# RWKV-style block: chunked linear attention with a block-quantised gated feed-forward

A Trainium2 kernel in raw Bass, and a series of changes to it. Each change is traced through the code, then its result is given.

The kernel walks a sequence of 1024 tokens in eight chunks of 128 for four batches, and `front` overlaps the mixing of one step with the tail of the step before it. The tensor engine does the transposes, projections and level matmuls into four PSUM tensors; ScalarE evicts and applies the table functions, while VectorE and Pool share the elementwise work, with VectorE quantising in blocks of 16 and Pool subtracting the rounding constant and scaling back. Within a chunk, seven levels double the block length, and after each level VectorE and Pool multiply parts of `rr` and `kk` by decay factors from `dt`. In step 0 the feed-forward weights in `raw` are also quantised in six pieces, using `hv`/`hmg` and `xv`/`xmg` in turn as scratch, and are then transposed. Order between engines comes from hand-written semaphores, most of them counted per step by `through` and `before`.

## The inputs

The reference program's inputs, by name, type and shape:

~~~text
L0_attn_x: float32 [4, 1024, 256]
L0_attn_miu_x: float32 [1, 1, 256]
L0_attn_lambda_: float32 [5, 1, 1, 256]
L0_attn_A_lora: float32 [256, 160]
L0_attn_B_lora: float32 [5, 32, 256]
L0_attn_td_miu: float32 [1, 1, 256]
L0_attn_td_A: float32 [256, 64]
L0_attn_td_B: float32 [64, 256]
L0_attn_u: float32 [4, 64]
L0_attn_Wr: float32 [256, 256]
L0_attn_Wk: float32 [256, 256]
L0_attn_Wv: float32 [256, 256]
L0_attn_Wg: float32 [256, 256]
L0_attn_Wo: float32 [256, 256]
L0_attn_gn_gamma: float32 [256]
L0_attn_gn_beta: float32 [256]
L0_ffn_w_gate: float32 [704, 256]
L0_ffn_w_up: float32 [704, 256]
L0_ffn_w_down: float32 [256, 704]
~~~

## The kernel

This version passes the check below. Parts that the changes do not touch are left out, as marked.

~~~python
from contextlib import ExitStack
import concourse.bass as bass
from concourse import mybir
F32 = mybir.dt.float32
I32 = mybir.dt.int32
U32 = mybir.dt.uint32
ALU = mybir.AluOpType
ACT = mybir.ActivationFunctionType
AX = mybir.AxisListType
P = 128
B, T, C = 4, 1024, 256
L = 128
CHUNKS = T // L
HALVES = C // P
HS = 64
H = C // HS
UNITS = B * H
N = B * L
R_LORA, TD_R, MIXES = 32, 64, 5
I = 704
BLOCK = 16
HI = I // 2
NB = HI // BLOCK
MASKED = 5
KT = -(-I // P)
REST = I - (KT - 1) * P
PIECE = I
PIECES = 3 * C * I // P // PIECE
GU_TILES = 2 * I // P
LEVELS = [1 << n for n in range(7)]
W_MIX, K_MIX, V_MIX, R_MIX, G_MIX = range(MIXES)
LN_EPS = 1e-5
GN_EPS = 1e-5 * H
MAGIC = 1.5 * 2.0 ** 22
BELOW = 1.0 - 2.0 ** -24
EXPONENT = 0x7F800000
MIU_X, LAMBDA, TD_MIU, U_BONUS, GAMMA, BETA = 0, 2, 12, 14, 16, 18
VECS = 20
HBS = HALVES * B
DT_AT = {m: 2 * HBS * L - 2 * HBS * L // m for m in LEVELS + [L]}
MASK_AT = {m: L - L // m for m in LEVELS}
class Count:
    def __init__(self):
        self.n, self.base, self.per_step, self.step = 0, 0, 0, 0
    def next_step(self, step):
        if isinstance(step, int) and step == 1:
            self.base = self.n
        else:
            self.per_step = self.per_step or self.n
        self.n, self.step = 0, step - 1
    def one(self):
        self.n += 1
        return 1
    def total(self):
        return self.step * self.per_step + (self.base + self.n)
def through(step, n=1):
    return step * n + n
def before(step, n=1):
    return step * n
def later(step):
    return not isinstance(step, int) or step > 0
def bcast(ap, n):
    shape = list(ap.shape) + [n]
    return ap.unsqueeze(len(ap.shape)).broadcast_to(shape)
def build(nc, x, vecs, w_lora, b_lora, td_a, td_b, w_proj, w_gu, w_dn, ident, masks, head_ones, out):
    with ExitStack() as ctx:
        def sb(name, shape, dt=F32):
            return ctx.enter_context(nc.sbuf_tensor(name, shape, dt))
# ... lines 69 to 98 left out
        ee = sb("ee", [P, HALVES, N])
        dt = sb("dt", [P, 2 * HBS * L])
        kk = sb("kk", [P, HBS, L])
        rr = sb("rr", [P, HBS, 2, L])
        vv = sb("vv", [P, B, C])
        gg = sb("gg", [P, HALVES, N])
        rk = sb("rk", [P, HBS, L])
        bon = sb("bon", [P, B, H])
        att = sb("att", [P, UNITS, L])
        ktok = sb("ktok", [P, HALVES * B, P])
        state = sb("state", [P, HALVES * B, HS])
        vb = sb("vb", [P, B, C])
        yy = sb("yy", [P, B, C])
        gnst = sb("gnst", [P, UNITS, 6])
        gns = sb("gns", [P, 5, UNITS])
        zz = sb("zz", [P, HALVES, N])
        sg = sb("sg", [P, 2, HI])
        hm = sb("hm", [P, HI])
        hv = sb("hv", [P, 2, HI])
        hmg = sb("hmg", [P, 2, HI])
        hsc = sb("hsc", [P, 2, 2, NB])
        hx = sb("hx", [P, 2, I])
        hxt = sb("hxt", [P, KT, P])
        fo = sb("fo", [P, B, C])
        ot = sb("ot", [P, B, C])
        pair = [ctx.enter_context(nc.psum_tensor(f"pair{n}", [P, 1024], F32)) for n in range(2)]
        ft = ctx.enter_context(nc.psum_tensor("ft", [P, 1024], F32))
        gu = ctx.enter_context(nc.psum_tensor("gu", [P, 1024], F32))
        dn = ft[:, 768:1024]
        def sem(name):
            return ctx.enter_context(nc.semaphore(name))
        s_const, s_raw = sem("s_const"), sem("s_raw")
        s_xl, s_store = sem("s_xl"), sem("s_store")
        s_txn, s_txq, s_lora, s_miu, s_tda, s_wmm = sem("s_txn"), sem("s_txq"), sem("s_lora"), sem("s_miu"), sem("s_tda"), sem("s_wmm")
        s_kmm, s_vmm, s_rmm, s_gmm, s_bonmm = sem("s_kmm"), sem("s_vmm"), sem("s_rmm"), sem("s_gmm"), sem("s_bonmm")
        s_lev, s_tk, s_ymm, s_kv, s_tyn, s_omm = sem("s_lev"), sem("s_tk"), sem("s_ymm"), sem("s_kv"), sem("s_tyn"), sem("s_omm")
        s_gu, s_trh, s_dn, s_wt = sem("s_gu"), sem("s_trh"), sem("s_dn"), sem("s_wt")
        s_res, s_xnt, s_lh, s_xqt, s_tdh, s_dec = sem("s_res"), sem("s_xnt"), sem("s_lh"), sem("s_xqt"), sem("s_tdh"), sem("s_dec")
        s_k, s_v, s_r, s_g, s_ktok, s_z0 = sem("s_k"), sem("s_v"), sem("s_r"), sem("s_g"), sem("s_ktok"), sem("s_z0")
        s_sg, s_hxt, s_wev, s_keep = sem("s_sg"), sem("s_hxt"), sem("s_wev"), sem("s_keep")
        s_init, s_lnvar, s_xn, s_xm, s_mix, s_tree = sem("s_init"), sem("s_lnvar"), sem("s_xn"), sem("s_xm"), sem("s_mix"), sem("s_tree")
        s_bon, s_rup, s_msk, s_y, s_gnvar, s_state = sem("s_bon"), sem("s_rup"), sem("s_msk"), sem("s_y"), sem("s_gnvar"), sem("s_state")
        s_z, s_xqn, s_att, s_hm, s_hqn, s_fo, s_wq = sem("s_z"), sem("s_xqn"), sem("s_att"), sem("s_hm"), sem("s_hqn"), sem("s_fo"), sem("s_wq")
        s_clear, s_pinit, s_dx, s_xx, s_rk, s_kup, s_vb = sem("s_clear"), sem("s_pinit"), sem("s_dx"), sem("s_xx"), sem("s_rk"), sem("s_kup"), sem("s_vb")
        s_lnr, s_yn, s_xq, s_hx, s_wsc = sem("s_lnr"), sem("s_yn"), sem("s_xq"), sem("s_hx"), sem("s_wsc")
        dve_own, act_own, pool_own = sem("dve_own"), sem("act_own"), sem("pool_own")
        dve_did, act_did, pool_did = Count(), Count(), Count()
        x_v = x.rearrange("b (c t) k -> c t b k", t=L)
        out_v = out.rearrange("b (c t) k -> c t b k", t=L)
        CONST_LOADS = 11
        weight_groups = []
        for j0 in range(0, GU_TILES, 4):
            tiles = [(j * C + h * P, P) for j in range(j0, min(j0 + 4, GU_TILES)) for h in range(HALVES)]
            weight_groups.append((-(-(tiles[-1][0] + P) // PIECE), tiles))
        for t0 in range(0, KT, 4):
            tiles = [(4 * PIECE + j * I + t * P, min(P, I - t * P)) for t in range(t0, min(t0 + 4, KT)) for j in range(HALVES)]
            weight_groups.append((PIECES, tiles))
        block = ctx.enter_context(nc.Block())
        @block.sync
        def _(sp):
            def load(step):
                if later(step):
                    sp.wait_ge(s_res, before(step))
                    sp.wait_ge(s_xn, before(step))
                sp.dma_start(xl[:], x_v[step]).then_inc(s_xl, 16)
            def store(step):
                sp.wait_ge(s_att, through(step))
                sp.wait_ge(s_fo, through(step, 4))
                sp.dma_start(out_v[step], ot[:]).then_inc(s_store, 16)
            load(0)
            sp.wait_ge(s_clear, 1)
            sp.dma_start(vec[:], vecs).then_inc(s_const, 16)
            sp.dma_start(ident_sb[:], ident).then_inc(s_const, 16)
            sp.dma_start(walora[:, :, 0:MIXES * R_LORA], w_lora.rearrange("(h p) c -> p h c", p=P)).then_inc(s_const, 16)
            for f in range(4):
                sp.dma_start(wblora[R_LORA * f:R_LORA * (f + 1), f, :], b_lora[f]).then_inc(s_const, 16)
            sp.dma_start(wblora[0:R_LORA, 4, :], b_lora[4]).then_inc(s_const, 16)
            sp.dma_start(wtda[:, :, 0:TD_R], td_a.rearrange("(h p) c -> p h c", p=P)).then_inc(s_const, 16)
            sp.dma_start(wtdb[0:TD_R, :], td_b).then_inc(s_const, 16)
            sp.dma_start(wproj[:].rearrange("p w h c -> p (w h) c"), w_proj.rearrange("(w p) c -> p w c", p=P)).then_inc(s_const, 16)
            sp.dma_start(raw[:, 0:4 * PIECE].rearrange("p (j c) -> p j c", c=C), w_gu.rearrange("(j p) c -> p j c", p=P)).then_inc(s_raw, 16)
            sp.dma_start(raw[:, 4 * PIECE:6 * PIECE].rearrange("p (j c) -> p j c", c=I), w_dn.rearrange("(j p) c -> p j c", p=P)).then_inc(s_raw, 16)
            sp.dma_start(masks_sb[:], masks).then_inc(s_raw, 16)
            sp.dma_start(bonus_w[:].rearrange("p h c -> p (h c)"), head_ones).then_inc(s_raw, 16)
            load(1)
            load(2)
            store(0)
            with sp.Fori(2, CHUNKS - 1) as step:
                load(step + 1)
                store(step - 1)
            store(CHUNKS - 2)
            store(CHUNKS - 1)
            sp.wait_ge(s_store, 16 * CHUNKS)
        @block.tensor
        def _(pe):
            def head_transposes(step):
                pe.wait_ge(s_xn, through(step))
                for h in range(HALVES):
                    for b in range(B):
                        at = h * N + b * L
                        t = pe.transpose(pair[1][:, at:at + L], xn[:, b, h * P:(h + 1) * P], ident_sb[:])
                t.then_inc(s_txn, 1)
            def head_transposes_q(step):
                pe.wait_ge(s_xq, through(step))
                if later(step):
                    pe.wait_ge(s_fo, before(step, 4))
                for h in range(HALVES):
                    for b in range(B):
                        at = h * N + b * L
                        t = pe.transpose(ft[:, at:at + L], xq[:, b * C + h * P:b * C + (h + 1) * P], ident_sb[:])
                t.then_inc(s_txq, 1)
            def mix(f, to):
                for h in range(HALVES):
                    mm = pe.matmul(to[:, h * N:(h + 1) * N], wblora[:, f, h * P:(h + 1) * P], lh[:, f // 4, :], start=True, stop=True)
                mm.then_inc(s_miu, 1)
            def project(to, w, f):
                for h in range(HALVES):
                    for k in range(HALVES):
                        mm = pe.matmul(to[:, h * N:(h + 1) * N], wproj[:, w, k, h * P:(h + 1) * P], xx[:, f, k, :],
                                       start=(k == 0), stop=(k == HALVES - 1))
                return mm
# ... lines 220 to 233 left out
            def hidden_transposes(step, b):
                pe.wait_ge(s_hx, before(step, 8) + 2 * b + 2)
                if b == 0:
                    pe.wait_ge(s_xqt, through(step))
                else:
                    pe.wait_ge(s_fo, before(step, 4) + b)
                for t in range(KT):
                    w = P if t < KT - 1 else REST
                    tr = pe.transpose(ft[0:w, t * P:(t + 1) * P], hx[:, b % 2, t * P:t * P + w], ident_sb[:])
                tr.then_inc(s_trh, 1)
            def down(step, b):
                pe.wait_ge(s_hxt, before(step, 4) + b + 1)
                for t in range(KT):
                    w = P if t < KT - 1 else REST
                    mm = pe.matmul(dn, hxt[0:w, t, :], wdn[0:w, t, :], start=(t == 0), stop=(t == KT - 1))
                mm.then_inc(s_dn, 1)
            def level(step, n):
# ... lines 251 to 254 left out
                else:
                    pe.wait_ge(s_rup, before(step, 7) + n)
                    pe.wait_ge(s_kup, before(step, 7) + n)
                if n == 1:
# ... lines 259 to 267 left out
            def front(step, mixing=True, tail=True):
                prev = step - 1
                if tail:
                    pe.wait_ge(s_keep, through(prev, 2))
                    pe.wait_ge(s_rup, through(prev, 7))
                    pe.wait_ge(s_kup, through(prev, 7))
                    if later(prev):
# ... lines 275 to 409 left out
            for g, (pieces, tiles) in enumerate(weight_groups):
                pe.wait_ge(s_wsc, pieces)
                if g >= 2:
                    pe.wait_ge(s_wev, g - 1)
# ... lines 414 to 416 left out
                t.then_inc(s_wt, 1)
            pe.wait_ge(s_wev, len(weight_groups))
            levels(0)
            front(1)
# ... lines 421 to 428 left out
        def _(act):
            def head_xnt(step):
                act.wait_ge(s_txn, through(step))
                if later(step):
                    act.wait_ge(s_xx, before(step, 5))
                    act.wait_ge(s_xm, before(step))
                    act.copy(xnt[:, :, 0:1], xnt[:, :, L:L + 1]).then_inc(act_own, act_did.one())
                    act.wait_ge(act_own, act_did.total())
                act.copy(xnt0, pair[1][:].rearrange("p (n t) -> p n t", t=L)).then_inc(s_xnt, 1)
            def head_xqt(step):
                act.wait_ge(s_txq, through(step))
                if later(step):
                    act.wait_ge(s_gu, before(step, 8))
                act.copy(xqt[:], ft[:].rearrange("p (h n) -> p h n", h=HALVES)).then_inc(s_xqt, 1)
            def head_xn(step):
                act.wait_ge(s_lnr, through(step))
                if later(step):
                    act.wait_ge(s_txn, before(step))
                    act.wait_ge(s_xqn, before(step))
                for b in range(B):
                    ins = act.activation(xn[:, b, :], xl[:, b, :], ACT.Identity, bias=lns[:, 2, b:b + 1], scale=lns[:, 3, b:b + 1])
                    if b < B - 1:
                        ins.then_inc(act_own, act_did.one())
                ins.then_inc(s_xn, 1)
            def keep_block(step, n):
                m = LEVELS[n]
                act.wait_ge(s_msk, through(step, MASKED))
                act.wait_ge(s_lev, before(step, 7) + n + 1)
                for pair_of in range(L // (2 * m)):
                    keys, queries = slice(2 * m * pair_of, 2 * m * pair_of + m), slice(2 * m * pair_of + m, 2 * m * (pair_of + 1))
                    src = pair[n % 2][keys].rearrange("p (u n m) -> p u n m", u=UNITS, m=m)[:, :, pair_of, :]
                    ins = act.copy(att[keys, :, queries], src)
                    if pair_of < L // (2 * m) - 1:
                        ins.then_inc(act_own, act_did.one())
                ins.then_inc(s_keep, 1)
            def silu(step, u):
                act.wait_ge(s_gu, before(step, 8) + u + 1)
                if u >= 2:
                    act.wait_ge(s_hm, before(step, 8) + u - 1)
                elif later(step):
                    act.wait_ge(s_hm, before(step, 8))
                act.activation(sg[:, u % 2, :], gu[:, 0:HI], ACT.Silu).then_inc(s_sg, 1)
            def hidden(step, b):
                act.wait_ge(s_trh, before(step, 4) + b + 1)
                if b:
                    act.wait_ge(s_dn, before(step, 4) + b)
                elif later(step):
                    act.wait_ge(s_dn, before(step, 4))
                act.copy(hxt[:, 0:KT - 1, :], ft[:, 0:(KT - 1) * P].rearrange("p (t n) -> p t n", n=P)).then_inc(act_own, act_did.one())
                act.copy(hxt[0:REST, KT - 1, :], ft[0:REST, (KT - 1) * P:KT * P]).then_inc(s_hxt, 1)
            def both(ap):
                return ap.rearrange("p (h n) -> p h n", h=HALVES)
            def front(step, mixing=True, tail=True):
# ... lines 482 to 506 left out
                if mixing:
                    act.wait_ge(s_wmm, through(step))
                    if later(step):
                        act.wait_ge(s_state, before(step))
                        act.wait_ge(s_kup, before(step, 7))
                        act.wait_ge(s_rup, before(step, 7))
                        act.wait_ge(s_dec, before(step))
                    for h in range(HALVES):
                        act.activation(ee[:, h, :], pair[1][:, h * N:(h + 1) * N], ACT.Exp,
                                       bias=vec[:, TD_MIU + h:TD_MIU + h + 1]).then_inc(act_own, act_did.one())
                    act.wait_ge(act_own, act_did.total())
                    act.activation(dt[:, 0:HBS * L], ee[:].rearrange("p h n -> p (h n)"), ACT.Exp, scale=-1.0).then_inc(s_dec, 1)
                if tail:
                    act.wait_ge(s_tyn, through(prev))
# ... lines 521 to 578 left out
            for g, (_, tiles) in enumerate(weight_groups):
# ... lines 580 to 586 left out
                else:
                    act.copy(wdn[:, KT - n:KT - 1, :], src[:, 0:(n - 1) * C].rearrange("p (t c) -> p t c", c=C)).then_inc(act_own, act_did.one())
                    act.copy(wdn[0:REST, KT - 1, :], src[0:REST, (n - 1) * C:n * C]).then_inc(s_wev, 1)
            levels(0)
            act_did.next_step(1)
# ... lines 592 to 602 left out
        def _(v):
            def quantise(src, vbuf, mbuf, sc):
                blocks = src.rearrange("p (n k) -> p n k", k=BLOCK)
                v.tensor_reduce(sc[:, 0, :], blocks, AX.X, ALU.max, apply_absolute_value=True).then_inc(dve_own, dve_did.one())
                v.wait_ge(dve_own, dve_did.total())
                v.tensor_scalar(sc[:, 0, :], sc[:, 0, :], 1.0 / 6.0, 1e-12, ALU.mult, ALU.max).then_inc(dve_own, dve_did.one())
                v.wait_ge(dve_own, dve_did.total())
                v.reciprocal(sc[:, 1, :], sc[:, 0, :]).then_inc(dve_own, dve_did.one())
                v.wait_ge(dve_own, dve_did.total())
                v.tensor_tensor(vbuf.rearrange("p (n k) -> p n k", k=BLOCK), blocks, bcast(sc[:, 1, :], BLOCK), ALU.mult).then_inc(dve_own, dve_did.one())
                v.wait_ge(dve_own, dve_did.total())
                v.tensor_scalar(mbuf.bitcast(I32), vbuf.bitcast(I32), EXPONENT, None, ALU.bitwise_and).then_inc(dve_own, dve_did.one())
                v.wait_ge(dve_own, dve_did.total())
                v.tensor_scalar(mbuf, mbuf, 1.0, MAGIC, ALU.max, ALU.mult).then_inc(dve_own, dve_did.one())
                v.wait_ge(dve_own, dve_did.total())
                return v.scalar_tensor_tensor(vbuf, vbuf, BELOW, mbuf, ALU.mult, ALU.add)
            def weight_piece(n):
                if n == 0:
                    v.wait_ge(s_raw, 64)
                if n >= 2:
                    v.wait_ge(s_wsc, n - 1)
                if n == 5:
                    v.wait_ge(s_xq, 1)
                vbuf, mbuf = (xv[:, 0:PIECE], xmg[:, 0:PIECE]) if n % 2 else (hv[:].rearrange("p u c -> p (u c)"), hmg[:].rearrange("p u c -> p (u c)"))
                quantise(raw[:, n * PIECE:(n + 1) * PIECE], vbuf, mbuf, wsc[:, n % 2]).then_inc(s_wq, 1)
            def combine(st, o, count, eps, sign=1):
                m, var, d = o[:, 0, :], o[:, 1, :], o[:, 2, :]
                v.tensor_tensor(m, st[:, :, 1], st[:, :, 4], ALU.add).then_inc(dve_own, dve_did.one())
                v.tensor_tensor(d, st[:, :, 1], st[:, :, 4], ALU.subtract).then_inc(dve_own, dve_did.one())
                v.tensor_tensor(var, st[:, :, 2], st[:, :, 5], ALU.add).then_inc(dve_own, dve_did.one())
                v.wait_ge(dve_own, dve_did.total())
                v.tensor_scalar(m, m, 0.5 * sign, None, ALU.mult).then_inc(dve_own, dve_did.one())
                v.tensor_tensor(d, d, d, ALU.mult).then_inc(dve_own, dve_did.one())
                v.wait_ge(dve_own, dve_did.total())
                v.scalar_tensor_tensor(var, d, count / 4.0, var, ALU.mult, ALU.add).then_inc(dve_own, dve_did.one())
                v.wait_ge(dve_own, dve_did.total())
                return v.tensor_scalar(var, var, 1.0 / count, eps, ALU.mult, ALU.add)
            def head_stats(step):
                v.wait_ge(s_xl, through(step, 16))
                for b in range(B):
                    v.bn_stats(lnst[:, b, :], xl[:, b, :]).then_inc(dve_own, dve_did.one())
                v.wait_ge(dve_own, dve_did.total())
                combine(lnst, lns, C, LN_EPS, sign=-1).then_inc(s_lnvar, 1)
            def head_quant(step):
                v.wait_ge(s_xn, through(step))
                if later(step):
                    v.wait_ge(s_xq, before(step))
                else:
                    v.wait_ge(s_wsc, 4)
                quantise(xn[:].rearrange("p b c -> p (b c)"), xv[:], xmg[:], xsc).then_inc(s_xqn, 1)
            def shift_mix(step):
                v.wait_ge(s_dx, through(step))
                if later(step):
                    v.wait_ge(s_lora, before(step))
                for h in range(HALVES):
                    ins = v.scalar_tensor_tensor(xmt[:, h, :].rearrange("p (b t) -> p b t", b=B), dxt[:, h, :].rearrange("p (b t) -> p b t", b=B),
                                                 vec[:, MIU_X + h:MIU_X + h + 1], xnt0[:, h * B:(h + 1) * B, :], ALU.mult, ALU.add)
                    if h == 0:
                        ins.then_inc(dve_own, dve_did.one())
                ins.then_inc(s_xm, 1)
            def stream(step, f, n, src):
                v.wait_ge(s_miu, before(step, 5) + n + 1)
                if n == 0 and later(step):
                    v.wait_ge(s_gmm, before(step))
                for h in range(HALVES):
                    lam = vec[:, LAMBDA + 2 * f + h:LAMBDA + 2 * f + h + 1]
                    ins = v.scalar_tensor_tensor(xx[:, f, h, :], src[:, h * N:(h + 1) * N], lam, dxt[:, h, :], ALU.add, ALU.mult)
                    if h == 0:
                        ins.then_inc(dve_own, dve_did.one())
                ins.then_inc(s_mix, 1)
            def ffn_unit(step, u):
                v.wait_ge(s_sg, before(step, 8) + u + 1)
                v.tensor_tensor(hm[:], gu[:, 512:512 + HI], sg[:, u % 2, :], ALU.mult).then_inc(s_hm, 1)
                v.wait_ge(s_hm, before(step, 8) + u + 1)
                if u >= 2:
                    v.wait_ge(s_hx, before(step, 8) + u - 1)
                elif later(step):
                    v.wait_ge(s_hx, before(step, 8))
                else:
                    v.wait_ge(s_wsc, PIECES)
                quantise(hm[:], hv[:, u % 2, :], hmg[:, u % 2, :], hsc[:, u % 2]).then_inc(s_hqn, 1)
            def add_down(step, b):
                v.wait_ge(s_dn, before(step, 4) + b + 1)
                v.wait_ge(s_res, through(step))
                to = fo if b < B - 1 else ot
                if b == B - 1:
                    v.wait_ge(s_att, through(step))
                v.tensor_tensor(to[:, b, :], dn, to[:, b, :], ALU.add).then_inc(s_fo, 1)
            def rescale_queries(step, n):
                m = LEVELS[n]
                v.wait_ge(s_lev, before(step, 7) + n + 1)
                if n:
                    v.wait_ge(s_rup, before(step, 7) + n)
                over = dt[:, DT_AT[m]:DT_AT[m] + HBS * L // m].rearrange("p (n k two) -> p n k two", n=HBS, two=2)[:, :, :, 0]
                r = rr[HS:P, :, 1, :].rearrange("p n (k two m) -> p n k two m", two=2, m=m)[:, :, :, 1, :]
                if m > 1:
                    v.tensor_tensor(r, r, bcast(over[HS:P], m), ALU.mult).then_inc(s_rup, 1)
                else:
                    v.tensor_tensor(r[:, :, :, 0], r[:, :, :, 0], over[HS:P], ALU.mult).then_inc(s_rup, 1)
            def keep_level(step, n):
                m = LEVELS[n]
                nb = L // (2 * m)
                v.wait_ge(s_pinit, 1)
                v.wait_ge(s_lev, before(step, 7) + n + 1)
                if n:
                    v.wait_ge(s_msk, before(step, MASKED) + n)
                elif later(step):
                    v.wait_ge(s_ymm, before(step))
                to = att[:].rearrange("p u (n two m) -> p u n two m", two=2, m=m)
                data = pair[n % 2][:].rearrange("p (u n m) -> p u n m", u=UNITS, m=m)
                mask = masks_sb[:, MASK_AT[m]:MASK_AT[m] + nb]
                mask = mask.unsqueeze(1).broadcast_to([P, UNITS, nb])
                if m > 1:
                    ins = v.copy_predicated(to[:, :, :, 1, :], bcast(mask, m), data)
                else:
                    ins = v.copy_predicated(to[:, :, :, 1, 0], mask, data[:, :, :, 0])
                ins.then_inc(s_msk, 1)
            def front(step, mixing=True, tail=True):
                prev = step - 1
                if mixing:
                    shift_mix(step)
                if not tail:
                    weight_piece(0)
                    weight_piece(1)
                if tail:
                    add_down(prev, 1)
# ... lines 729 to 732 left out
                    v.tensor_tensor(yy[:].rearrange("p b (h j) -> p h b j", j=P), pair[0][:].rearrange("p (h b j) -> p h b j", b=B, j=P),
                                    vb[:].rearrange("p b (h j) -> p h b j", j=P), ALU.add).then_inc(s_y, 1)
                    v.wait_ge(s_y, through(prev))
                    for u in range(UNITS):
                        b, h = u // H, u % H
                        v.bn_stats(gnst[:, u, :], yy[:, b, h * HS:(h + 1) * HS]).then_inc(dve_own, dve_did.one())
                    v.wait_ge(dve_own, dve_did.total())
                    combine(gnst, gns, HS, GN_EPS).then_inc(s_gnvar, 1)
                    ffn_unit(prev, 4)
                    v.wait_ge(s_kv, through(prev))
                    chunk = dt[:, DT_AT[L]:DT_AT[L] + HBS]
                    v.tensor_tensor(state[:], state[:], bcast(chunk, HS), ALU.mult).then_inc(dve_own, dve_did.one())
                    v.wait_ge(dve_own, dve_did.total())
                    for q in range(2):
                        rows = slice(q * HS, q * HS + HS)
                        kv = pair[1][rows, :].rearrange("p (n j) -> p n j", j=P)[:, :, q * HS:(q + 1) * HS]
                        ins = v.tensor_tensor(state[rows, :, :], kv, state[rows, :, :], ALU.add)
                        if q == 0:
                            ins.then_inc(dve_own, dve_did.one())
                    ins.then_inc(s_state, 1)
                if mixing:
                    stream(step, W_MIX, 0, pair[0])
                    stream(step, K_MIX, 1, pair[1])
                if tail:
                    ffn_unit(prev, 5)
                else:
                    weight_piece(2)
                if mixing:
                    stream(step, V_MIX, 2, pair[1])
                    if not tail:
                        weight_piece(3)
                    head_quant(step)
                if tail:
                    v.wait_ge(s_z0, through(prev))
                    v.tensor_tensor(zz[:], zz[:], gg[:], ALU.mult).then_inc(s_z, 1)
                    add_down(prev, 2)
                if mixing:
                    stream(step, R_MIX, 3, pair[1])
                if tail:
                    ffn_unit(prev, 6)
                    v.wait_ge(s_omm, through(prev))
                    v.wait_ge(s_fo, before(prev, 4) + 3)
                    if later(prev):
                        v.wait_ge(s_store, before(prev, 16))
                    v.tensor_tensor(ot[:], pair[1][:].rearrange("p (b c) -> p b c", b=B), fo[:], ALU.add).then_inc(s_att, 1)
                if mixing:
                    if not tail:
                        weight_piece(4)
                    stream(step, G_MIX, 4, pair[0])
                if tail:
                    ffn_unit(prev, 7)
                if mixing:
                    v.wait_ge(s_dec, through(step))
                    for m in LEVELS:
                        two = dt[:, DT_AT[m]:DT_AT[m] + HBS * L // m].rearrange("p (n two) -> p n two", two=2)
                        ins = v.tensor_tensor(dt[:, DT_AT[2 * m]:DT_AT[2 * m] + HBS * L // (2 * m)], two[:, :, 0], two[:, :, 1], ALU.mult)
                        if m < LEVELS[-1]:
                            ins.then_inc(dve_own, dve_did.one())
                            v.wait_ge(dve_own, dve_did.total())
                    ins.then_inc(s_tree, 1)
                    v.wait_ge(s_r, through(step))
                    v.wait_ge(s_k, through(step))
                    if later(step):
                        v.wait_ge(s_bonmm, before(step))
                    v.tensor_tensor(rk[:], pair[1][:].rearrange("p (n t) -> p n t", t=L), kk[:], ALU.mult).then_inc(s_rk, 1)
                if tail:
                    add_down(prev, 3)
# ... lines 800 to 830 left out
            for h in range(HALVES):
                v.tensor_scalar(bonus_w[:, h, :], bonus_w[:, h, :], vec[:, U_BONUS + h:U_BONUS + h + 1], None, ALU.mult).then_inc(dve_own, dve_did.one())
            front(0, tail=False)
            levels(0)
# ... lines 835 to 846 left out
        def _(pool):
            def head_rstd(step):
                pool.wait_ge(s_lnvar, through(step))
                pool.tensor_tensor(lns[:, 3, :], lns[:, 1, :], expo[:, 0:B], ALU.pow).then_inc(pool_own, pool_did.one())
                pool.wait_ge(pool_own, pool_did.total())
                pool.tensor_tensor(lns[:, 2, :], lns[:, 0, :], lns[:, 3, :], ALU.mult).then_inc(s_lnr, 1)
            def head_scale(step):
                pool.wait_ge(s_xqn, through(step))
                if later(step):
                    pool.wait_ge(s_txq, before(step))
                pool.tensor_tensor(xq[:], xv[:], xmg[:], ALU.subtract).then_inc(pool_own, pool_did.one())
                pool.wait_ge(pool_own, pool_did.total())
                q3 = xq[:].rearrange("p (n k) -> p n k", k=BLOCK)
                pool.tensor_tensor(q3, q3, bcast(xsc[:, 0, :], BLOCK), ALU.mult).then_inc(s_xq, 1)
            def shift(step):
                pool.wait_ge(s_xnt, through(step))
                if later(step):
                    pool.wait_ge(s_xm, before(step))
                    pool.wait_ge(s_mix, before(step, 5))
                pool.tensor_tensor(dxt[:].rearrange("p h (b t) -> p (h b) t", b=B), xnt[:, :, 0:L], xnt0, ALU.subtract).then_inc(s_dx, 1)
            def add_x(step, f, n):
                pool.wait_ge(s_mix, before(step, 5) + n + 1)
                x3 = xx[:, f].rearrange("p h (b t) -> p (h b) t", b=B)
                pool.tensor_tensor(x3, x3, xnt0, ALU.add).then_inc(s_xx, 1)
            def scale_hidden(step, u):
                pool.wait_ge(s_hqn, before(step, 8) + u + 1)
                if u % 2 == 0 and u >= 4:
                    pool.wait_ge(s_trh, before(step, 4) + u // 2 - 1)
                elif u % 2 == 0 and later(step):
                    pool.wait_ge(s_trh, before(step, 4))
                to = hx[:, (u // 2) % 2, (u % 2) * HI:(u % 2 + 1) * HI]
                pool.tensor_tensor(to, hv[:, u % 2, :], hmg[:, u % 2, :], ALU.subtract).then_inc(pool_own, pool_did.one())
                pool.wait_ge(pool_own, pool_did.total())
                to = to.rearrange("p (n k) -> p n k", k=BLOCK)
                pool.tensor_tensor(to, to, bcast(hsc[:, u % 2, 0, :], BLOCK), ALU.mult).then_inc(s_hx, 1)
            def scale_weights(n):
                pool.wait_ge(s_wq, n + 1)
                piece = raw[:, n * PIECE:(n + 1) * PIECE]
                vbuf, mbuf = (xv[:, 0:PIECE], xmg[:, 0:PIECE]) if n % 2 else (hv[:].rearrange("p u c -> p (u c)"), hmg[:].rearrange("p u c -> p (u c)"))
                pool.tensor_tensor(piece, vbuf, mbuf, ALU.subtract).then_inc(pool_own, pool_did.one())
                pool.wait_ge(pool_own, pool_did.total())
                blocks = piece.rearrange("p (n k) -> p n k", k=BLOCK)
                pool.tensor_tensor(blocks, blocks, bcast(wsc[:, n % 2, 0, :], BLOCK), ALU.mult).then_inc(s_wsc, 1)
            def rescale_keys(step, n):
                m = LEVELS[n]
                pool.wait_ge(s_lev, before(step, 7) + n + 1)
                if n:
                    pool.wait_ge(s_kup, before(step, 7) + n)
                over = dt[:, DT_AT[m]:DT_AT[m] + HBS * L // m].rearrange("p (n two) -> p n two", two=2)[:, :, 1]
                k = kk[:].rearrange("p b (n two m) -> p (b n) two m", two=2, m=m)[:, :, 0, :]
                before_r = dt[0:HS, DT_AT[m]:DT_AT[m] + HBS * L // m].rearrange("p (n k two) -> p n k two", n=HBS, two=2)[:, :, :, 0]
                r = rr[0:HS, :, 0, :].rearrange("p n (k two m) -> p n k two m", two=2, m=m)[:, :, :, 1, :]
                if m > 1:
                    pool.tensor_tensor(k, k, bcast(over, m), ALU.mult).then_inc(pool_own, pool_did.one())
                    pool.tensor_tensor(r, r, bcast(before_r, m), ALU.mult).then_inc(s_kup, 1)
                else:
                    pool.tensor_tensor(k[:, :, 0], k[:, :, 0], over, ALU.mult).then_inc(pool_own, pool_did.one())
                    pool.tensor_tensor(r[:, :, :, 0], r[:, :, :, 0], before_r, ALU.mult).then_inc(s_kup, 1)
            def front(step, mixing=True, tail=True):
                prev = step - 1
                y3 = yy[:].rearrange("p b (h j) -> p (b h) j", j=HS)
                if mixing:
                    shift(step)
                if tail:
                    pool.wait_ge(s_gnvar, through(prev))
                    pool.tensor_tensor(gns[:, 3, :], gns[:, 1, :], expo[:], ALU.pow).then_inc(pool_own, pool_did.one())
                    pool.tensor_tensor(y3, y3, bcast(gns[:, 0, :], HS), ALU.subtract).then_inc(pool_own, pool_did.one())
                    scale_hidden(prev, 4)
                else:
                    scale_weights(0)
                    scale_weights(1)
                if mixing:
                    add_x(step, W_MIX, 0)
                    add_x(step, K_MIX, 1)
                if tail:
                    pool.wait_ge(pool_own, pool_did.total())
                    pool.tensor_tensor(y3, y3, bcast(gns[:, 3, :], HS), ALU.mult).then_inc(s_yn, 1)
                    scale_hidden(prev, 5)
                else:
                    scale_weights(2)
                if mixing:
                    add_x(step, V_MIX, 2)
                    if not tail:
                        scale_weights(3)
                    head_scale(step)
                if mixing:
                    add_x(step, R_MIX, 3)
                if tail:
                    scale_hidden(prev, 6)
                else:
                    scale_weights(4)
                if mixing:
                    add_x(step, G_MIX, 4)
                if tail:
                    scale_hidden(prev, 7)
                else:
                    scale_weights(5)
            def levels(step, more=True):
                pool.wait_ge(s_tree, through(step))
# ... lines 946 to 954 left out
                if later(step):
                    pool.wait_ge(s_y, before(step))
                pool.tensor_tensor(vb[:].rearrange("p b (h j) -> p (b h) j", j=HS), vv[:].rearrange("p b (h j) -> p (b h) j", j=HS),
                                   bcast(bon[:].rearrange("p b h -> p (b h)"), HS), ALU.mult).then_inc(s_vb, 1)
                scale_hidden(step, 2)
                rescale_keys(step, 4)
# ... lines 961 to 989 left out
def kernel(**inputs):
# ... lines 991 to 1020 left out
    args = [nc.dram_tensor(f"in_{n}", v.shape, mybir.dt.from_np(v.dtype), kind="ExternalInput").ap() for n, v in arrays.items()]
    out = nc.dram_tensor("out", (B, T, C), F32, kind="ExternalOutput").ap()
# ... lines 1023 to 1026 left out
~~~

## The check

Each version is built for the chip and then run in the instruction-level simulator with its race detector on. The run must end, and the outputs must be finite and agree with the reference within bounds. A version can fail by a data race (a PSUM bank conflict among them), a semaphore race, a deadlock, NaN or inf, wrong values, a read of memory that it has not written, or a refusal by the build. The simulator fills memory that was never written with NaN and refuses most reads of bytes that still belong to an earlier tile.

## Change 1, to the kernel above

~~~diff
--- before.py
+++ after.py
@@ -117,10 +117,16 @@
         hv = sb("hv", [P, 2, HI])
         hmg = sb("hmg", [P, 2, HI])
         hsc = sb("hsc", [P, 2, 2, NB])
-        hx = sb("hx", [P, 2, I])
-        hxt = sb("hxt", [P, KT, P])
         fo = sb("fo", [P, B, C])
-        ot = sb("ot", [P, B, C])
+        end = 0
+        def in_raw(width):
+            nonlocal end
+            end += width
+            return raw[:, end - width:end]
+        hx = in_raw(2 * I).rearrange("p (n c) -> p n c", n=2)
+        hxt = in_raw(KT * P).rearrange("p (t c) -> p t c", c=P)
+        vb = in_raw(B * C).rearrange("p (b c) -> p b c", c=C)
+        ot = in_raw(B * C).rearrange("p (b c) -> p b c", c=C)
         pair = [ctx.enter_context(nc.psum_tensor(f"pair{n}", [P, 1024], F32)) for n in range(2)]
         ft = ctx.enter_context(nc.psum_tensor("ft", [P, 1024], F32))
         gu = ctx.enter_context(nc.psum_tensor("gu", [P, 1024], F32))
@@ -138,6 +144,7 @@
         s_sg, s_hxt, s_wev, s_keep = sem("s_sg"), sem("s_hxt"), sem("s_wev"), sem("s_keep")
         s_init, s_lnvar, s_xn, s_xm, s_mix, s_tree = sem("s_init"), sem("s_lnvar"), sem("s_xn"), sem("s_xm"), sem("s_mix"), sem("s_tree")
         s_bon, s_rup, s_msk, s_y, s_gnvar, s_state = sem("s_bon"), sem("s_rup"), sem("s_msk"), sem("s_y"), sem("s_gnvar"), sem("s_state")
+        s_xql, s_wlo = sem("s_xql"), sem("s_wlo")
         s_z, s_xqn, s_att, s_hm, s_hqn, s_fo, s_wq = sem("s_z"), sem("s_xqn"), sem("s_att"), sem("s_hm"), sem("s_hqn"), sem("s_fo"), sem("s_wq")
         s_clear, s_pinit, s_dx, s_xx, s_rk, s_kup, s_vb = sem("s_clear"), sem("s_pinit"), sem("s_dx"), sem("s_xx"), sem("s_rk"), sem("s_kup"), sem("s_vb")
         s_lnr, s_yn, s_xq, s_hx, s_wsc = sem("s_lnr"), sem("s_yn"), sem("s_xq"), sem("s_hx"), sem("s_wsc")
@@ -150,6 +157,7 @@
         for j0 in range(0, GU_TILES, 4):
             tiles = [(j * C + h * P, P) for j in range(j0, min(j0 + 4, GU_TILES)) for h in range(HALVES)]
             weight_groups.append((-(-(tiles[-1][0] + P) // PIECE), tiles))
+        GU_GROUPS = len(weight_groups)
         for t0 in range(0, KT, 4):
             tiles = [(4 * PIECE + j * I + t * P, min(P, I - t * P)) for t in range(t0, min(t0 + 4, KT)) for j in range(HALVES)]
             weight_groups.append((PIECES, tiles))
@@ -164,7 +172,7 @@
             def store(step):
                 sp.wait_ge(s_att, through(step))
                 sp.wait_ge(s_fo, through(step, 4))
-                sp.dma_start(out_v[step], ot[:]).then_inc(s_store, 16)
+                sp.dma_start(out_v[step], ot).then_inc(s_store, 16)
             load(0)
             sp.wait_ge(s_clear, 1)
             sp.dma_start(vec[:], vecs).then_inc(s_const, 16)
~~~

The change drops the separate tensors for `hx`, `hxt` and `ot`, rebinds those names and `vb` to consecutive slices of `raw`, and declares two semaphores and `GU_GROUPS`. Two things are to be checked: whether Pool's first write of `vb` comes after the tensor engine's last weight transpose out of `raw`, and whether the four slices fit inside `raw` without overlapping.

In Pool's `levels` the write of `vb[:]` stands ahead of `rescale_keys(step, 4)`, which in step 0 waits for `s_kup` at 4. `rescale_keys` itself adds to `s_kup`, once per level, and Pool's `front` does not call it, so levels 0 to 3 are rescaled ahead of the `vb` write. The fourth of those waits for `s_lev` at 4, which needs the tensor engine's level matmuls. That engine enters `levels(0)` behind `pe.wait_ge(s_wev, len(weight_groups))`: three groups from 11 `GU_TILES` and two from `KT` = 6, so five evictions of finished transposes. Every weight transpose has read `raw` before Pool writes `vb`. `hx` and `hxt` lie below column 4 × 704 = 2816, in the columns loaded from `w_gu`: their first writes wait, through `s_hqn`, `s_sg` and `s_gu`, for matmuls on the evicted copies of those weights. `ot` is first written after `s_fo` reaches 3, so after matmuls on the evicted `wdn`.

The widths are `2 * I` = 1408, `KT * P` = 768 and twice `B * C` = 1024. `end` moves through 1408, 2176, 3200 and 4224, and each slice starts where the last one ended. The load into `raw[:, 4 * PIECE:6 * PIECE]` reaches column 6 × 704 = 4224, so the slices fill columns 0 to 4224 of `raw` exactly and are disjoint. The views keep the old shapes.

Verdict: it passes the check.

Result: the version passed the check.

## Change 2, to the kernel above

~~~diff
--- before.py
+++ after.py
@@ -648,7 +648,7 @@
                 if later(step):
                     v.wait_ge(s_xq, before(step))
                 else:
-                    v.wait_ge(s_wsc, 4)
+                    v.wait_ge(s_wsc, 2)
                 quantise(xn[:].rearrange("p b c -> p (b c)"), xv[:], xmg[:], xsc).then_inc(s_xqn, 1)
             def shift_mix(step):
                 v.wait_ge(s_dx, through(step))
~~~

The change lowers the wait that `head_quant` makes in step 0 from four to two counts of `s_wsc`. Two things are to be checked: whether `scale_weights(3)` has finished reading `xv` and `xmg` before `head_quant` writes them in step 0, and whether `weight_piece(5)` writes those buffers only after `head_scale` has read them.

VectorE's `front` for step 0 issues `weight_piece(3)` and directly after it `head_quant`. Piece 3 has `n % 2` equal to 1, so it leaves its values in `xv[:, 0:PIECE]` and `xmg[:, 0:PIECE]`. Pool reads them in `scale_weights(3)`, once `s_wq` stands at 4, and brings `s_wsc` to 4 with the product that follows its subtraction.

`weight_piece(3)` has itself waited for `s_wsc` at `n - 1` = 2, so the new wait in `head_quant` is already met by `scale_weights(0)` and `scale_weights(1)`. The other wait, on `s_xn`, reports ScalarE's normalised input, which was made before piece 3. The first three instructions of `quantise` touch only `xsc` and the source; the fourth writes `vbuf`, here all 1024 columns of `xv`. Nothing holds it until Pool's subtraction has read the 704 columns of piece 3.

`weight_piece(5)` still has `v.wait_ge(s_xq, 1)`. `head_scale` raises `s_xq` after a `pool_own` wait on the subtraction that reads both buffers, so that place holds. The write of `xv` in `head_quant` is unordered.

Verdict: it fails with a data race.

Result: the version failed with a data race.

~~~text
RaceCondition: Single-core race (core 0)
WRITE(xv) without proper synchronization with prior op READ(xv) which is Pool instruction #27, but this WRITE is only synchronized with Pool instructions through #22.
Prior Instruction I-3621 :  PL TensorTensor wait:S[s_wq]>=4 out=[dt.float32@raw_set+2112:[[4224, 128], [1, 704]]] in=[dt.float32@xv_set:[[1024, 128], [1, 704]], dt.float32@xmg_set:[[1024, 128], [1, 704]]] op=AluOpType.subtract  update:S[pool_own]++1
Current Instruction I-2157 : DVE TensorTensor wait:S[dve_own]>=43 out=[dt.float32@xv_set:[[1024, 128], [1, 1024]]] in=[dt.float32@xn_set:[[1024, 128], [1, 1024]], dt.float32@xsc_set+64:[[128, 128], [1, 64], [0, 16]]] op=AluOpType.mult  update:S[dve_own]++1
~~~

## Change 3, to the kernel above

~~~diff
--- before.py
+++ after.py
@@ -894,8 +894,8 @@
                     pool.wait_ge(s_kup, before(step, 7) + n)
                 over = dt[:, DT_AT[m]:DT_AT[m] + HBS * L // m].rearrange("p (n two) -> p n two", two=2)[:, :, 1]
                 k = kk[:].rearrange("p b (n two m) -> p (b n) two m", two=2, m=m)[:, :, 0, :]
-                before_r = dt[0:HS, DT_AT[m]:DT_AT[m] + HBS * L // m].rearrange("p (n k two) -> p n k two", n=HBS, two=2)[:, :, :, 0]
-                r = rr[0:HS, :, 0, :].rearrange("p n (k two m) -> p n k two m", two=2, m=m)[:, :, :, 1, :]
+                before_r = dt[HS:P, DT_AT[m]:DT_AT[m] + HBS * L // m].rearrange("p (n k two) -> p n k two", n=HBS, two=2)[:, :, :, 0]
+                r = rr[HS:P, :, 1, :].rearrange("p n (k two m) -> p n k two m", two=2, m=m)[:, :, :, 1, :]
                 if m > 1:
                     pool.tensor_tensor(k, k, bcast(over, m), ALU.mult).then_inc(pool_own, pool_did.one())
                     pool.tensor_tensor(r, r, bcast(before_r, m), ALU.mult).then_inc(s_kup, 1)
~~~

The change moves Pool's query product in `rescale_keys` from partitions `0:HS`, slot 0 of `rr` to partitions `HS:P`, slot 1, with `dt` rows to match. Two things are to be checked: whether `rescale_queries` and `rescale_keys` write disjoint parts of `rr` within a level, and whether every half of `rr` that the level matmuls read has received its factor.

`rescale_queries` multiplies `rr[HS:P, :, 1, :]` after `s_lev`, and the new `r` names that slice after the same count with no wait on `s_rup`, so the two writes are neither disjoint nor ordered. `rr[0:HS, :, 0, :]` is in neither product, so half of the queries lose their factor.

A third conflict lies inside Pool. The key product covers `kk` on all 128 partitions; the query product follows at once on partitions 64 to 127, with no wait on `pool_own` between them. The check deals out a Pool instruction's partitions sixteen per core, counted from its first one. Partitions 64 to 79 belong to core 4 in the key product and to core 0 in the query product. The Trainium skill's page "GPSIMD Engine Reference" states that a core starts the next instruction as soon as its own share is done, while other cores may still be at work.

Core 0 can thus read `rr` and `dt` in partitions where core 4 is still reading. This clash stands as soon as Pool issues the second product, before that product touches `rr`, so it is met ahead of the other two.

Verdict: it fails with a data race.

Result: the version failed with a data race.

~~~text
RaceCondition: Serialization hazard (Pool instruction with Q7 core 4 reading SBUF partitions 64-79 then Pool instruction with Q7 core 0 reading SBUF partitions 64-79): the earlier instruction is Pool instruction #37 and engine Pool is only synchronized with Pool instructions through #36 when the current instruction issues; two Q7 cores both reading, or both writing, the same 16 SBUF partitions at the same time can corrupt data and hang the Pool engine (seen on trn2 hardware). Make the Pool engine wait for the earlier instruction's completion before it issues the current one.
Earlier instruction:
I-3643 :  PL TensorTensor wait:S[s_lev]>=1 out=[dt.float32@kk_set:[[1024, 128], [2, 512]]] in=[dt.float32@kk_set:[[1024, 128], [2, 512]], dt.float32@dt_set+1:[[2048, 128], [2, 512]]] op=AluOpType.mult  update:S[pool_own]++1
Current instruction:
[cut]
~~~

## Change 4, to the kernel above

~~~diff
--- before.py
+++ after.py
@@ -621,8 +621,6 @@
                     v.wait_ge(s_raw, 64)
                 if n >= 2:
                     v.wait_ge(s_wsc, n - 1)
-                if n == 5:
-                    v.wait_ge(s_xq, 1)
                 vbuf, mbuf = (xv[:, 0:PIECE], xmg[:, 0:PIECE]) if n % 2 else (hv[:].rearrange("p u c -> p (u c)"), hmg[:].rearrange("p u c -> p (u c)"))
                 quantise(raw[:, n * PIECE:(n + 1) * PIECE], vbuf, mbuf, wsc[:, n % 2]).then_inc(s_wq, 1)
             def combine(st, o, count, eps, sign=1):
~~~

The change removes the wait on `s_xq` that `weight_piece` makes for its last piece, leaving the wait on `s_wsc`. Two things are to be checked: whether the waits VectorE passes before `weight_piece(5)`, such as that on `s_r`, order its writes after `head_scale` reads `xv` and `xmg`, and whether the `s_wsc` wait covers the reads of `scale_weights(3)`.

Pool's `front(0)` issues `scale_weights(3)`, then `head_scale`, then `add_x(step, R_MIX, 3)`. The subtraction in `head_scale` reads `xv` and `xmg`, and `pool.wait_ge(pool_own, pool_did.total())` holds Pool until it has completed. The later `add_x` is therefore issued only after that read is over, and it finishes `xx[:, R_MIX]`, the operand of the r projection.

On VectorE, `v.wait_ge(s_r, through(step))` guards the `rk` product, which takes r from `pair[1]`. That r cannot exist until `project` has consumed the sum that Pool's `add_x` wrote. Once VectorE is past this wait, `head_scale` has read both buffers, and `weight_piece(5)`, which the printed lines of `front` do not call and so can only follow them, writes them later on the same in-order queue.

For `n` = 5 the remaining wait asks for `s_wsc` at 4. The count rises by one per piece, and the fourth comes from the product in `scale_weights(3)`, issued after a `pool_own` wait on the subtraction that reads `xv` and `xmg`. That product also ends the use of `wsc[:, 1]`, which piece 5 overwrites. Every earlier reader is covered.

Verdict: it passes the check.

Result: the version passed the check.
